# A change to a kernel

A Trainium2 kernel in raw Bass. Each change is traced through the code before it is run; then its result is given, and at the end why.

## The inputs

From the reference program:

~~~python
kernel_name = 'mk_xattn_ffn_d2_seqx_r4_f005d8'
~~~

The reference program's inputs, by name, type and shape:

~~~text
x: float32 [4, 512, 512]
ctx_1024: float32 [4, 512, 256]
L0_xattn_Wq: float32 [512, 2048]
L0_xattn_Wk: float32 [256, 2048]
L0_xattn_Wv: float32 [256, 2048]
L0_xattn_Wo: float32 [2048, 512]
L0_xattn_gq: float32 [128]
L0_xattn_gk: float32 [128]
L0_ffn_SU_ug: float32 [512]
L0_ffn_SU_dp: float32 [2048]
L0_ffn_Wscale_ug: float32 [4096]
L0_ffn_Wscale_dp: float32 [512]
L0_ffn_W_up: float32 [2048, 512]
L0_ffn_W_gate: float32 [2048, 512]
L0_ffn_W_down: float32 [512, 2048]
L1_xattn_in_proj_w: float32 [512, 256]
L1_xattn_conv_w: float32 [512, 4]
L1_xattn_conv_b: float32 [512]
L1_xattn_x_proj_w: float32 [48, 512]
L1_xattn_dt_proj_w: float32 [512, 16]
L1_xattn_dt_proj_b: float32 [512]
L1_xattn_A_log: float32 [512, 16]
L1_xattn_D: float32 [512]
L1_ffn_Wr: float32 [16, 512]
L1_ffn_bias: float32 [16]
L1_ffn_Wg: float32 [16, 512, 256]
L1_ffn_Wu: float32 [16, 512, 256]
L1_ffn_Wd: float32 [16, 256, 512]
L1_ffn_sWg: float32 [512, 256]
L1_ffn_sWu: float32 [512, 256]
L1_ffn_sWd: float32 [256, 512]
~~~

## The kernel

This version passes the check below. Parts that the changes do not touch are left out, as marked.

~~~python
from contextlib import ExitStack
import concourse.bass as bass
from concourse import mybir
F32 = mybir.dt.float32
F32R = mybir.dt.float32r
ALU = mybir.AluOpType
ACT = mybir.ActivationFunctionType
AX_X = mybir.AxisListType.X
P = 128
B = 4
S = 512
TB = S // P
DIM = 512
KD = DIM // P
CD = 256
KC = CD // P
# ... lines 17 to 19 left out
    def __init__(self, eng, sem, base=0):
        self.eng, self.sem, self.base, self.n = eng, sem, base, 0
# ... lines 22 to 39 left out
    def sb(self, name, shape, dt=F32):
        return self.stack.enter_context(self.nc.sbuf_tensor(f"{self.stage}_{name}", shape, dt))
# ... lines 42 to 46 left out
    def ps(self, name, shape, dt=F32):
        return self.stack.enter_context(self.nc.psum_tensor(f"{self.stage}_{name}", shape, dt))
    def sem(self, name):
        self.sems.append(self.nc.alloc_semaphore(f"{self.stage}_{name}"))
        return self.sems[-1]
# ... lines 52 to 56 left out
def split_product(pe, out, lhs, rhs, start, stop):
    (lh, ll), (rh, rl) = lhs, rhs
    pe.matmul(out, lh, rh, start=start, stop=False)
    pe.matmul(out, lh, rl, start=False, stop=False)
    return pe.matmul(out, ll, rh, start=False, stop=stop)
# ... lines 62 to 72 left out
def stage_norm(nc, stage, xs, xT, ident, x=None, ctx=None, ctxT=None, rowsout=None):
    with Scope(nc, stage) as m:
        ident_sb = m.sb("ident", [P, P])
        normed = [m.sb(f"normed{i}", [P, TB, DIM]) for i in range(2)]
# ... lines 77 to 85 left out
        s_ident = m.sem("ident_in")
        s_x = [m.sem(f"x_in{b}") for b in range(B)]
        s_dve = m.sem("dve_steps")
        s_normed, s_tr, s_hi, s_lo = m.sem("normed"), m.sem("transposed"), m.sem("hi"), m.sem("lo")
# ... lines 90 to 195 left out
def stage_attention(nc, xs, xT, ctxT, Wq, Wk, Wv, Wo, gq, gk, W_gate, W_up, guT, ident):
    D = P
# ... lines 198 to 202 left out
    scale = D ** -0.5
# ... lines 204 to 210 left out
    with Scope(nc, "att") as m:
        ident_sb = m.sb("ident", [P, P])
# ... lines 213 to 281 left out
        with m.block() as block:
# ... lines 283 to 480 left out
            def _(act):
# ... lines 482 to 484 left out
                def q_parts(j, h):
                    bank = ps_w[(2, 0)[h]]
                    act.wait_ge(s_q, 2 * j + h + 1)
                    act.copy(qT[:, 0, h, :], bank[:, :]).then_inc(s_qhi, 1)
                    act.activation(qsq[:, h, :], bank[:, :], ACT.Square).then_inc(s_qsq, 1)
                def kt_hi(j, h):
                    act.wait_ge(s_kt, 2 * j + h + 1)
                    act.activation(kT[:, 0, h, :], ps_w[1 + h][:, :], ACT.Copy, scale=gain[:, 0:1]).then_inc(s_kthi, 1)
                def v_hi(j, half):
                    act.wait_ge(s_v, 2 * j + half + 1)
                    act.copy(v[:, 0, 2 * half:2 * half + 2, :], ps_w[half][:, :]).then_inc(s_vhi, 1)
                def exp(i, n):
                    act.wait_ge(s_max, 8 * i + n + 1)
                    act.activation(probs[:, n, :], ps_s[n % 2][:, :], ACT.Exp, bias=bias[:, n:n + 1],
                                   scale=rq[:, n:n + 1], accum_out=sums[:, n:n + 1]).then_inc(s_exp, 1)
                def pt_hi(i, b, h, k):
                    n = (TB + 1) * h + k
                    act.wait_ge(s_pt, TURNS * i + n + 1)
                    act.copy(pT[:, 0, k, :], ps_pt[(b + n) % 2][:, :, :]).then_inc(s_pthi, 1)
                def ffn_hi(hp, i, b):
                    act.wait_ge(s_pt, TURNS * i + TB + 1)
                    act.wait_ge(s_fst, 16 * (i + 1))
                    act.copy(fT[:, 0, :, :], ps_pt[(b + TB) % 2][:, :, :]).then_inc(s_fhi, 1)
                def o_hi(i, h):
                    act.wait_ge(s_pv, 2 * i + h + 1)
                    act.copy(oT[:, 0, h, :], ps_o[:, :]).then_inc(s_ohi, 1)
# ... lines 511 to 617 left out
            def _(dve):
                def split_w(own, hp, cols):
                    dve.wait_ge(s_raw, 48 * (hp + 1))
                    own.after(dve.tensor_copy(w[:, 0, cols], raw[:, cols]))
                    dve.tensor_tensor(w[:, 1, cols], raw[:, cols], w[:, 0, cols].bitcast(F32),
# ... lines 623 to 645 left out
                def scale_k(j):
                    dve.wait_ge(s_rk, j + 1)
                    for n in range(TB * HP):
                        t, h = divmod(n, HP)
# ... lines 650 to 659 left out
                def v_lo(j, half):
                    dve.wait_ge(s_vhi, 2 * j + half + 1)
                    rows = slice(2 * half, 2 * half + 2)
                    dve.tensor_tensor(v[:, 1, rows, :], ps_w[half][:, :].rearrange("p (a n) -> p a n", a=2),
# ... lines 664 to 693 left out
                dve.scalar_tensor_tensor(gain[:, :], gains[:, 0:1], scale, gains[:, 1:2], ALU.mult,
# ... lines 695 to 778 left out
STATES = 16
RANK = 16
ET = DIM // P
def stage_prep(nc, xs, uT0, hs, wdT, W_down, Wscale_dp, SU, ctxT, in_proj, conv_w, conv_b, x_proj, dt_proj, dt_bias,
               u_d, delta_d, du_d, bc_d, ident, had):
    INTER = W_down.shape[1]
    NB = INTER // P
    AG = NB // KD
    DN = KD * AG
    LEVELS = NB.bit_length() - 1
    assert LEVELS % 2 == 0
# ... lines 790 to 796 stand in the diff
        had_r = m.sb("had", [P, P], F32R)
# ... lines 798 to 804 stand in the diff
        dt_raw = m.sb("dt_raw", [P, ET, RANK])
        inT = m.sb("inT", [P, 2, KC, DIM], F32R)
        xT = m.sb("xT", [P, ET, NX])
        dtT = m.sb("dtT", [RANK, DIM])
# ... lines 809 to 811 left out
        cx = [m.sb(f"cx{i}", [P, 2, KC, S], F32R) for i in range(2)]
        conv = [m.sb(f"conv{i}", [P, S]) for i in range(CONVS)]
        us = [m.sb(f"u{i}", [P, ET, S]) for i in range(US)]
        dbl = m.sb("dbl", [NX, S])
        mag = m.sb("mag", [P, ET, S])
        soft = m.sb("soft", [P, ET, S])
        relu = [m.sb(f"relu{i}", [P, ET, S]) for i in range(2)]
        du = m.sb("du", [P, ET, S])
# ... lines 820 to 823 left out
        newton = m.sb("newton", [P, TB])
        rstd = m.sb("rstd", [P, TB])
# ... lines 826 to 837 stand in the diff
        s_dr, s_dout, s_bf = m.sem("down_rotated"), m.sem("down_out"), m.sem("butterflies")
        s_wst = m.sem("down_stored")
        s_t, s_te, s_tl = m.sem("turned"), m.sem("turned_out"), m.sem("turned_lo")
        s_cx = [m.sem(f"cx_in{i}") for i in range(2)]
        s_x, s_conv, s_u, s_dve = m.sem("x"), m.sem("conv"), m.sem("u"), m.sem("dve_steps")
# ... lines 843 to 849 stand in the diff
        with m.block() as block:
# ... lines 851 to 857 stand in the diff
                    sp.dma_start(cx[b % 2][:, :, :, :].bitcast(F32), ctxT[b]).then_inc(s_cx[b % 2], 16)
                def store_u(b):
                    sp.wait_ge(s_u, ET * (b + 1))
# ... lines 861 to 919 stand in the diff
            @block.tensor
            def _(pe):
                def turn_down(n):
# ... lines 923 to 974 stand in the diff
                def step_size(b, t):
                    n = b * ET + t
                    if t == 0:
# ... lines 978 to 1035 stand in the diff
                    if t == 0:
                        act.wait_ge(s_rs, 1)
                    if t >= 2:
                        act.wait_ge(s_tr, t - 1)
                    act.activation(normed[t % 2], xs[:, t, :], ACT.Identity, bias=shift[:, t:t + 1],
                                   scale=rstd[:, t:t + 1]).then_inc(s_nrm, 1)
# ... lines 1042 to 1060 stand in the diff
                    if b >= US and t == 0:
                        act.wait_ge(s_ust[b % US], 16 * (b // US))
                        act.wait_ge(s_du, b - US + 1)
                    act.activation(us[b % US][:, t, :], conv[n % CONVS][:, :], ACT.Silu, bias=cb[:, t:t + 1]).then_inc(s_u, 1)
# ... lines 1065 to 1071 stand in the diff
                    n = b * ET + t
                    act.wait_ge(s_z, n + 1)
                    if b and t == 0:
# ... lines 1075 to 1081 stand in the diff
                    act.wait_ge(s_mag, ET * (b + 1))
                    act.activation(mag[:, :, :], mag[:, :, :], ACT.Exp, scale=-1.0).then_inc(s_ex, 1)
                def softplus(b):
                    act.wait_ge(s_ex, b + 1)
                    if b:
                        act.wait_ge(s_delta, b)
                    if b < B - 1:
                        act.activation(soft[:, :, :], mag[:, :, :], ACT.Ln, bias=1.0).then_inc(s_soft, 1)
# ... lines 1090 to 1144 stand in the diff
                        for two, op in ((0, ALU.add), (1, ALU.subtract)):
                            pool.tensor_tensor(d_v[:, :, two, :], s_v[:, :, 0, :], s_v[:, :, 1, :], op).then_inc(s_bf, 1)
            @block.vector
            def _(dve):
                own = Steps(dve, s_dve)
                def spread():
# ... lines 1151 to 1156 left out
                    own.after(dve.tensor_scalar(var_eps[:, :], meanvar[:, :, 1], LN_EPS, None, ALU.add))
                    newton_rsqrt(dve, own, rstd[:, :], var_eps[:, :], guess[:, :], newton[:, :])
                    dve.scalar_tensor_tensor(shift[:, :], meanvar[:, :, 0], -1.0, rstd[:, :], ALU.mult,
# ... lines 1160 to 1166 stand in the diff
                        dve.tensor_scalar(hs[:, 0, k, :], had_f[:, :], su[:, k:k + 1], None, ALU.mult).then_inc(s_hs, 1)
# ... lines 1168 to 1188 stand in the diff
                        ins = dve.scalar_tensor_tensor(c[:, j:S], x[:, 0:S - j], taps[:, t, i:i + 1], c[:, j:S], ALU.mult, ALU.add)
                        if j < TAPS - 1:
                            own.after(ins)
# ... lines 1192 to 1240 stand in the diff
    BLOCKS = INTER // P
    ALL = B * BLOCKS
    CHUNK = 4
    UNITS = BLOCKS * ET
    GU, ROWS, RING, BANKS = 3, 3, 4, 2
    DELTAS, DUS = 6, 8
    LAG = CHUNK - 1
    SC = DIM ** -0.5
    assert BLOCKS == STATES
    def unit(q):
        p, k = divmod(q, UNITS)
# ... lines 1252 to 1256 left out
    with Scope(nc, "mix") as m:
        ident_sb = m.sb("ident", [P, P])
# ... lines 1259 to 1271 left out
        work = [m.sb(f"work{i}", [P, DIM]) for i in range(2)]
        normT = m.sb("normT", [P, KD, S])
        uT = [uT0, m.sb("uT1", [P, 2, KD, S], F32R)]
        gu = [m.sb(f"gu{i}", [P, 2, 2, KD, P], F32R) for i in range(GU)]
        wd = [m.sb(f"wd{i}", [P, CHUNK, DIM]) for i in range(2)]
        sil = [m.sb(f"sil{i}", [P, S]) for i in range(2)]
        hT = [m.sb(f"hT{i}", [P, CHUNK, S]) for i in range(2)]
        delta = [m.sb(f"delta{i}", [P, S]) for i in range(DELTAS)]
        du = [m.sb(f"du{i}", [P, S]) for i in range(DUS)]
# ... lines 1281 to 1283 left out
        ps_g = [m.ps(f"gate{i}", [P, S]) for i in range(2)]
        ps_u = m.ps("up", [P, S])
        ps_y = m.ps("down", [P, DIM])
        state = [m.ps(f"state{i}", [P, S]) for i in range(BANKS)]
        spare = [m.ps(f"spare{i}", [P, DIM]) for i in range(2)]
# ... lines 1289 to 1302 left out
        s_nrm, s_tr, s_nT = m.sem("normed"), m.sem("transposed"), m.sem("transposed_out")
        s_rot, s_rhi, s_rlo = m.sem("rotated"), m.sem("rotated_hi"), m.sem("rotated_lo")
        s_skip, s_yd = m.sem("skipped"), m.sem("skip_added")
        s_z, s_gat, s_gt, s_res = m.sem("z_done"), m.sem("gated"), m.sem("gated_turned"), m.sem("res_done")
        with m.block() as block:
            @block.sync
            def _(sp):
# ... lines 1310 to 1317 left out
                def load_rows(g):
                    b, n = divmod(g, STATES)
                    if g >= ROWS:
                        sp.wait_ge(s_term, (g - ROWS + 1) * ET)
                    for j in range(2):
                        src = bc_d[b, j * STATES + n:j * STATES + n + 1, :]
# ... lines 1324 to 1326 left out
                def load_delta(i):
                    if i >= DELTAS:
                        sp.wait_ge(s_decay, last_unit(i - DELTAS) + 1)
                    sp.dma_start(delta[i % DELTAS][:, :], delta_d[i // ET, :, i % ET, :]).then_inc(s_delta[i % DELTAS], 16)
                def load_du(i):
                    if i >= DUS:
                        sp.wait_ge(s_drive, last_unit(i - DUS) + 1)
                    sp.dma_start(du[i % DUS][:, :], du_d[i // ET, :, i % ET, :]).then_inc(s_du[i % DUS], 16)
# ... lines 1335 to 1348 left out
                sp.dma_start(wsc[:, :], Wscale_ug.rearrange("(n p) -> p n", p=P), allow_slow_non_contiguous=True).then_inc(s_const, 16)
                sp.dma_start(sud[:, :], SU_dp.rearrange("(n p) -> p n", p=P), allow_slow_non_contiguous=True).then_inc(s_const, 16)
# ... lines 1351 to 1353 left out
                sp.dma_start(ident_sb[:, :], ident).then_inc(s_const, 16)
                sp.dma_start(d[:, :], skip.rearrange("(t p) -> p t", p=P), allow_slow_non_contiguous=True).then_inc(s_const, 16)
# ... lines 1356 to 1361 left out
                for s in range(ALL):
                    b, j = divmod(s, BLOCKS)
# ... lines 1364 to 1386 left out
            def _(pe):
                def gate(n):
                    b, j = divmod(n, BLOCKS)
                    w, x = gu[n % GU], uT[b % 2]
                    pe.wait_ge(s_gu[n % GU], 16 * (n // GU + 1))
                    if j == 0 and b:
                        pe.wait_ge(s_rlo, KD * b)
                    if n >= 2:
                        pe.wait_ge(s_silu, n - 1)
                    for k in range(KD):
                        mm = split_product(pe, ps_g[n % 2][:, :], (w[:, 0, 0, k, :], w[:, 0, 1, k, :]),
                                           (x[:, 0, k, :], x[:, 1, k, :]), k == 0, k == KD - 1)
                    mm.then_inc(s_gate, 1)
                def up(n):
# ... lines 1401 to 1403 left out
                    for k in range(KD):
                        mm = split_product(pe, ps_u[:, :], (w[:, 1, 0, k, :], w[:, 1, 1, k, :]),
                                           (x[:, 0, k, :], x[:, 1, k, :]), k == 0, k == KD - 1)
                    mm.then_inc(s_up, 1)
                def down(n):
                    c, t = divmod(n, TB)
# ... lines 1410 to 1415 left out
                    for k in range(CHUNK):
                        mm = pe.matmul(ps_y[:, :], hT[c % 2][:, k, tok], wd[c % 2][:, k, :], start=(k == 0), stop=(k == CHUNK - 1))
                    mm.then_inc(s_y, 1)
                def turn(b, t):
                    pe.wait_ge(s_nrm, TB * (b - 1) + t + 1)
                    if t >= 2:
                        pe.wait_ge(s_nT, TB * (b - 1) + t - 1)
                    elif b >= 2:
                        pe.wait_ge(s_rlo, KD * (b - 1))
                        if b >= 3:
                            pe.wait_ge(s_res, TB * (b - 2))
                    for k in range(KD):
                        tr = pe.transpose(spare[t % 2][:, k * P:(k + 1) * P], work[t % 2][:, k * P:(k + 1) * P], ident_sb[:, :])
                    tr.then_inc(s_tr, 1)
                def rotate(b, o):
                    if o < 2:
                        pe.wait_ge(s_nT, TB * b)
                    else:
                        pe.wait_ge(s_rlo, KD * (b - 1) + o - 1)
                    for k in range(KD):
                        g = 0 if hadamard_sign(k, o) > 0 else 1
                        mm = pe.matmul(spare[o % 2][:, :], hs[:, g, k, :], normT[:, k, :], start=(k == 0), stop=(k == KD - 1))
                    mm.then_inc(s_rot, 1)
                def turn_gated(b, t):
                    if t == 0:
                        pe.wait_ge(s_gat, ET * (b + 1))
                    if t < 2:
                        if b + 2 < B:
                            pe.wait_ge(s_rlo, KD * (b + 2))
                        elif b:
# ... lines 1446 to 1448 left out
                    for e in range(ET):
                        tr = pe.transpose(spare[t % 2][:, e * P:(e + 1) * P], y[b % 2][e][:, t * P:(t + 1) * P], ident_sb[:, :])
                    tr.then_inc(s_gt, 1)
# ... lines 1452 to 1456 left out
                for s in range(ALL):
                    b, j = divmod(s, BLOCKS)
# ... lines 1459 to 1463 left out
                    if b + 1 < B:
                        if j == 4:
                            turn(b + 1, 0)
                            turn(b + 1, 1)
                        if j == 5:
                            turn(b + 1, 2)
# ... lines 1470 to 1490 left out
            def _(act):
                def decay(q):
# ... lines 1493 to 1502 left out
                    act.activation(state[q % BANKS][:, :], delta[i % DELTAS][:, :], ACT.Exp,
                                   scale=a[:, t, n:n + 1]).then_inc(s_decay, 1)
                def silu(n):
# ... lines 1506 to 1509 left out
                    act.activation(sil[n % 2][:, :], ps_g[n % 2][:, :], ACT.Silu, scale=wsc[:, at:at + 1]).then_inc(s_silu, 1)
                def norm(b, t):
                    if t == 0:
                        act.wait_ge(s_rs, b)
                    if t >= 2:
                        act.wait_ge(s_tr, TB * (b - 1) + t - 1)
                    elif b >= 2:
                        act.wait_ge(s_yd, ET * (b - 2) + t + 3)
                    act.activation(work[t % 2][:, :], xs[:, b * TB + t, :], ACT.Identity, bias=shift[:, t:t + 1],
                                   scale=rstd[:, t:t + 1]).then_inc(s_nrm, 1)
                def turned(b, t):
# ... lines 1521 to 1523 left out
                    act.copy(normT[:, :, t * P:(t + 1) * P],
                             spare[t % 2][:, :].rearrange("p (k n) -> p k n", k=KD)).then_inc(s_nT, 1)
                def rotated(b, o):
                    act.wait_ge(s_rot, KD * (b - 1) + o + 1)
                    if b >= 2:
                        act.wait_ge(s_up, BLOCKS * (b - 1))
                    act.activation(uT[b % 2][:, 0, o, :], spare[o % 2][:, :], ACT.Copy, scale=SC).then_inc(s_rhi, 1)
                def z(b, t):
# ... lines 1532 to 1540 left out
                    act.activation(work[t % 2][:, :], xs[:, b * TB + t, :], ACT.Silu, bias=shift[:, c:c + 1],
                                   scale=rstd[:, c:c + 1]).then_inc(s_z, 1)
# ... lines 1543 to 1703 left out
                def rotated_lo(b, o):
                    dve.wait_ge(s_rhi, KD * (b - 1) + o + 1)
                    dve.scalar_tensor_tensor(uT[b % 2][:, 1, o, :], spare[o % 2][:, :], SC,
                                             uT[b % 2][:, 0, o, :].bitcast(F32), ALU.mult, ALU.subtract).then_inc(s_rlo, 1)
# ... lines 1708 to 1775 left out
def stage_shared_router(nc, xs, x, xT, gate_w, up_w, down_w, Wr, bias, ident, iota, before, token, plan):
    N = B * TB
# ... lines 1778 to 1786 left out
        ident_sb = m.sb("ident", [P, P])
        iota_sb = m.sb("iota", [P, P])
        before_sb = m.sb("before", [P, P])
# ... lines 1790 to 1826 left out
        pair = m.ps("pair", [P, 2, N, EXPERTS])
# ... lines 1828 to 1830 left out
        ps_t = bank[:, 0:KD * EXPERTS].rearrange("p (k e) -> p k e", k=KD)
        ps_l = bank[:, 0:N * EXPERTS].rearrange("p (n e) -> p n e", n=N)
        ps_s = bank[:, 0:EVEN]
        ps_c, ps_r = pair[:, 0, :, :], pair[:, 1, :, :]
        s_in = m.sem("in")
        s_t, s_whi, s_wlo, s_l = m.sem("turned"), m.sem("w_hi"), m.sem("w_lo"), m.sem("logits_done")
        s_st = m.sem("stored")
# ... lines 1838 to 2070 left out
        ident_sb = m.sb("ident", [P, P])
# ... lines 2072 to 2076 left out
        xT = [m.sb(f"xT{i}", [P, 2, KD, P], F32R) for i in range(2)]
# ... lines 2078 to 2080 left out
        ps_x = [m.ps(f"x{i}", [P, KD, P]) for i in range(2)]
# ... lines 2082 to 2096 left out
        s_st = m.sem("stored")
# ... lines 2098 to 2271 left out
        s_first, s_sum, s_st = m.sem("first_added"), m.sem("summed"), m.sem("stored")
# ... lines 2273 to 2310 left out
    normT = scratch("normT", (B, P, 2, KD, S))
# ... lines 2312 to 2314 left out
    u_d, delta_d, du_d = (scratch(n, (B, P, ET, S)) for n in ("u_d", "delta_d", "du_d"))
    bc_d = scratch("bc_d", (B, 2 * STATES, S))
# ... lines 2317 to 2326 left out
            uT0 = f.sb("uT0", [P, 2, KD, S], F32R)
            hs = f.sb("hs", [P, 2, KD, P])
# ... lines 2329 to 2365 left out
~~~

## The check

Each version is built for the chip and then run in the instruction-level simulator with its race detector on. The run must end, and the outputs must be finite and agree with the reference within bounds. A version can fail by a data race, a semaphore race, a deadlock, NaN or inf, wrong values, a read of memory that it has not written, or a refusal by the build. The simulator fills memory that was never written with NaN and refuses most reads of bytes that still belong to an earlier tile.

## Change 1, to the kernel above

~~~diff
--- before.py
+++ after.py
@@ -790,7 +790,7 @@
     NX = RANK + 2 * STATES
     TAPS = conv_w.shape[1]
     SC = DIM ** -0.5
-    CONVS, US = 4, 3
+    CONVS, US, WR = 4, 3, 3
     with Scope(nc, "prep") as m:
         ident_sb = m.sb("ident", [P, P])
         had_f = m.sb("had_f", [P, P])
@@ -798,7 +798,7 @@
         su = m.sb("su", [P, KD])
         dscale = m.sb("dscale", [P, KD])
         dsc = m.sb("dsc", [P, KD])
-        wraw = [m.sb(f"wraw{k}", [P, INTER]) for k in range(KD)]
+        wraw = [m.sb(f"wraw{k}", [P, INTER]) for k in range(WR)]
         dT = m.sb("dT", [P, 2, 2, DIM], F32R)
         half = m.sb("half", [P, INTER])
         x_raw = m.sb("x_raw", [NX, DIM])
@@ -826,12 +826,12 @@
         shift = m.sb("shift", [P, TB])
         in_raw = relu[0][:, :, 0:CD]
         normed = [relu[1][:, i, :] for i in range(2)]
-        normT = soft
-        ps_x = [m.ps(f"x{i}", [P, S]) for i in range(3)]
+        normT = m.sb("normT", [P, KD, S])
+        ps_x = [m.ps(f"x{i}", [P, S]) for i in range(2)]
         ps_d = m.ps("dbl_ps", [P, S])
         ps_z = [m.ps(f"z{i}", [P, S]) for i in range(2)]
-        turned = [m.ps(f"turned{i}", [P, DIM]) for i in range(2)]
-        s_dsin, s_ident, s_hin, s_su, s_in = (m.sem(f"{n}_in") for n in ("dscale", "ident", "had", "su", "weights"))
+        ps_t, ps_r, ps_n = m.ps("down_turned", [P, DIM]), m.ps("down_rotated", [P, DIM]), m.ps("first_turned", [P, DIM])
+        s_dsin, s_ident, s_hin, s_su, s_in, s_iin = (m.sem(f"{n}_in") for n in ("dscale", "ident", "had", "su", "weights", "in_proj"))
         s_had, s_hs, s_dsc = m.sem("had_rounded"), m.sem("had_signed"), m.sem("dscale_done")
         s_wraw = [m.sem(f"wraw_in{k}") for k in range(KD)]
         s_ws, s_dt, s_dhi, s_dlo = m.sem("w_scaled"), m.sem("down_turned"), m.sem("down_hi"), m.sem("down_lo")
@@ -843,7 +843,8 @@
         s_d, s_dbl = m.sem("dbl_made"), m.sem("dbl_copied")
         s_z, s_mag, s_relu = m.sem("z"), m.sem("mag_done"), m.sem("relu_done")
         s_ex, s_soft, s_delta, s_du = m.sem("exp_done"), m.sem("ln_done"), m.sem("delta_done"), m.sem("du_done")
-        s_st = [m.sem(f"stored_{n}") for n in ("bc", "delta", "du")]
+        s_bcst, s_dust = m.sem("stored_bc"), m.sem("stored_du")
+        s_dst = [m.sem(f"stored_delta{i}") for i in range(2)]
         s_ust = [m.sem(f"stored_u{i}") for i in range(US)]
         s_rs, s_nrm, s_tr, s_nT = m.sem("rstd_done"), m.sem("normed"), m.sem("transposed"), m.sem("transposed_out")
         s_rot, s_rhi, s_rlo = m.sem("rotated"), m.sem("rotated_hi"), m.sem("rotated_lo")
@@ -851,7 +852,9 @@
             @block.sync
             def _(sp):
                 def load_down(k):
-                    sp.dma_start(wraw[k][:, :], W_down[k * P:(k + 1) * P, :]).then_inc(s_wraw[k], 16)
+                    if k >= WR:
+                        sp.wait_ge(s_wst, 16 * (k - WR + 1))
+                    sp.dma_start(wraw[k % WR][:, :], W_down[k * P:(k + 1) * P, :]).then_inc(s_wraw[k], 16)
                 def load_ctx(b):
                     if b >= 2:
                         sp.wait_ge(s_x, ET * (b - 1))
@@ -861,59 +864,60 @@
                     sp.dma_start(u_d[b], us[b % US][:, :, :]).then_inc(s_ust[b % US], 16)
                 def store_bc(b):
                     sp.wait_ge(s_dbl, b + 1)
-                    sp.dma_start(bc_d[b], dbl[RANK:NX, :]).then_inc(s_st[0], 16)
+                    sp.dma_start(bc_d[b], dbl[RANK:NX, :]).then_inc(s_bcst, 16)
                 def store_delta(b):
                     sp.wait_ge(s_delta, b + 1)
-                    sp.dma_start(delta_d[b], relu[b % 2][:, :, :]).then_inc(s_st[1], 16)
+                    sp.dma_start(delta_d[b], relu[b % 2][:, :, :]).then_inc(s_dst[b % 2], 16)
                     sp.wait_ge(s_du, b + 1)
-                    sp.dma_start(du_d[b], du[:, :, :]).then_inc(s_st[2], 16)
+                    sp.dma_start(du_d[b], du[:, :, :]).then_inc(s_dust, 16)
                 def store_last_delta(t):
                     sp.wait_ge(s_delta, B + t)
-                    sp.dma_start(delta_d[B - 1, :, t, :], relu[(B - 1) % 2][:, t, :]).then_inc(s_st[1], 16)
+                    sp.dma_start(delta_d[B - 1, :, t, :], relu[(B - 1) % 2][:, t, :]).then_inc(s_dst[(B - 1) % 2], 16)
                     sp.wait_ge(s_du, B + t)
-                    sp.dma_start(du_d[B - 1, :, t, :], du[:, t, :]).then_inc(s_st[2], 16)
+                    sp.dma_start(du_d[B - 1, :, t, :], du[:, t, :]).then_inc(s_dust, 16)
                 def store_down(k):
                     sp.wait_ge(s_bf, 2 * LEVELS * (k + 1))
                     sp.dma_start(wdT[:, :, k * P:(k + 1) * P],
-                                 wraw[k][:, :].rearrange("p (a n) -> p a n", n=P)).then_inc(s_wst, 16)
-                load_down(0)
-                sp.dma_start(dscale[:, :], Wscale_dp.rearrange("(k p) -> p k", p=P), allow_slow_non_contiguous=True).then_inc(s_dsin, 16)
+                                 wraw[k % WR][:, :].rearrange("p (a n) -> p a n", n=P)).then_inc(s_wst, 16)
+                sp.dma_start(in_raw, in_proj.rearrange("(t p) d -> p t d", p=P)).then_inc(s_iin, 16)
+                sp.dma_start(ident_sb[:, :], ident).then_inc(s_ident, 16)
                 sp.dma_start(had_f[:, :], had).then_inc(s_hin, 16)
                 sp.dma_start(su[:, :], SU.rearrange("(k p) -> p k", p=P), allow_slow_non_contiguous=True).then_inc(s_su, 16)
-                sp.dma_start(ident_sb[:, :], ident).then_inc(s_ident, 16)
-                load_down(1)
-                sp.dma_start(in_raw, in_proj.rearrange("(t p) d -> p t d", p=P)).then_inc(s_in, 16)
-                load_down(2)
+                sp.dma_start(dscale[:, :], Wscale_dp.rearrange("(k p) -> p k", p=P), allow_slow_non_contiguous=True).then_inc(s_dsin, 16)
+                load_down(0)
                 sp.dma_start(x_raw[:, :], x_proj).then_inc(s_in, 16)
                 sp.dma_start(dt_raw[:, :, :], dt_proj.rearrange("(t p) r -> p t r", p=P)).then_inc(s_in, 16)
+                load_ctx(0)
                 sp.dma_start(taps[:, :, :], conv_w.rearrange("(t p) r -> p t r", p=P)).then_inc(s_in, 16)
                 sp.dma_start(cb[:, :], conv_b.rearrange("(t p) -> p t", p=P), allow_slow_non_contiguous=True).then_inc(s_in, 16)
                 sp.dma_start(db[:, :], dt_bias.rearrange("(t p) -> p t", p=P), allow_slow_non_contiguous=True).then_inc(s_in, 16)
-                load_down(3)
-                load_ctx(0)
+                load_down(1)
                 load_ctx(1)
+                load_down(2)
                 load_ctx(2)
                 store_u(0)
                 store_down(0)
                 store_bc(0)
                 load_ctx(3)
+                load_down(3)
                 store_u(1)
+                store_down(1)
                 store_bc(1)
-                store_down(1)
                 store_delta(0)
                 store_u(2)
+                store_bc(2)
                 store_down(2)
-                store_bc(2)
                 store_delta(1)
                 store_u(3)
-                store_down(3)
                 store_bc(3)
                 store_delta(2)
+                store_down(3)
                 for t in range(ET):
                     store_last_delta(t)
-                sp.wait_ge(s_st[0], 16 * B)
-                for q in s_st[1:]:
-                    sp.wait_ge(q, 16 * (B - 1 + ET))
+                sp.wait_ge(s_bcst, 16 * B)
+                sp.wait_ge(s_dst[0], 16 * B // 2)
+                sp.wait_ge(s_dst[1], 16 * (B // 2 - 1 + ET))
+                sp.wait_ge(s_dust, 16 * (B - 1 + ET))
                 for i in range(US):
                     sp.wait_ge(s_ust[i], 16 * len(range(i, B, US)))
                 sp.wait_ge(s_wst, 16 * KD)
@@ -923,52 +927,69 @@
                     k, g = divmod(n, AG)
                     if g == 0:
                         pe.wait_ge(s_ws, k + 1)
-                    if n >= 2:
-                        pe.wait_ge(s_dlo, n - 1)
+                    if n:
+                        pe.wait_ge(s_dlo, n)
                     for i in range(KD):
                         a = g * KD + i
-                        tr = pe.transpose(turned[n % 2][:, i * P:(i + 1) * P], wraw[k][:, a * P:(a + 1) * P], ident_sb[:, :])
+                        tr = pe.transpose(ps_t[:, i * P:(i + 1) * P], wraw[k % WR][:, a * P:(a + 1) * P], ident_sb[:, :])
                     tr.then_inc(s_dt, 1)
                 def rotate_down(n):
                     pe.wait_ge(s_dlo, n + 1)
-                    if n >= 2:
-                        pe.wait_ge(s_dout, n - 1)
-                    pe.matmul(ps_z[n % 2][:, :], had_r[:, :], dT[:, n % 2, 0, :], start=True, stop=False)
-                    pe.matmul(ps_z[n % 2][:, :], had_r[:, :], dT[:, n % 2, 1, :], start=False, stop=True).then_inc(s_dr, 1)
+                    if n:
+                        pe.wait_ge(s_dout, n)
+                    pe.matmul(ps_r[:, :], had_r[:, :], dT[:, n % 2, 0, :], start=True, stop=False)
+                    pe.matmul(ps_r[:, :], had_r[:, :], dT[:, n % 2, 1, :], start=False, stop=True).then_inc(s_dr, 1)
                 def turn(t):
                     pe.wait_ge(s_nrm, t + 1)
-                    if t >= 2:
-                        pe.wait_ge(s_nT, t - 1)
+                    if t:
+                        pe.wait_ge(s_nT, t)
                     for k in range(KD):
-                        tr = pe.transpose(ps_x[t % 2][:, k * P:(k + 1) * P], normed[t % 2][:, k * P:(k + 1) * P], ident_sb[:, :])
+                        tr = pe.transpose(ps_n[:, k * P:(k + 1) * P], normed[t % 2][:, k * P:(k + 1) * P], ident_sb[:, :])
                     tr.then_inc(s_tr, 1)
                 def rotate(o):
                     if o == 0:
                         pe.wait_ge(s_hs, 2 * KD)
                         pe.wait_ge(s_nT, TB)
-                    if o == KD - 1:
-                        pe.wait_ge(s_rlo, 1)
+                    else:
+                        pe.wait_ge(s_rlo, o)
                     for k in range(KD):
                         g = 0 if hadamard_sign(k, o) > 0 else 1
-                        mm = pe.matmul(ps_x[o % 3][:, :], hs[:, g, k, :], normT[:, k, :], start=(k == 0), stop=(k == KD - 1))
+                        mm = pe.matmul(ps_n[:, :], hs[:, g, k, :], normT[:, k, :], start=(k == 0), stop=(k == KD - 1))
                     mm.then_inc(s_rot, 1)
+                def turn_input(k):
+                    if k:
+                        pe.wait_ge(s_tl, k)
+                    for t in range(ET):
+                        tr = pe.transpose(ps_d[:, t * P:(t + 1) * P], in_raw[:, t, k * P:(k + 1) * P], ident_sb[:, :])
+                    tr.then_inc(s_t, 1)
+                def turn_rank():
+                    pe.wait_ge(s_in, 16 * 5)
+                    pe.wait_ge(s_tl, KC)
+                    for t in range(ET):
+                        tr = pe.transpose(ps_d[:, t * NX:(t + 1) * NX], x_raw[:, t * P:(t + 1) * P], ident_sb[0:NX, 0:NX])
+                    tr.then_inc(s_t, 1)
+                def turn_dt():
+                    pe.wait_ge(s_te, KC + 1)
+                    for t in range(ET):
+                        tr = pe.transpose(ps_d[0:RANK, t * P:(t + 1) * P], dt_raw[:, t, :], ident_sb[:, :])
+                    tr.then_inc(s_t, 1)
                 def channels(n):
                     b, t = divmod(n, ET)
                     if t == 0:
                         pe.wait_ge(s_cx[b % 2], 16 * (b // 2 + 1))
-                    if n >= 3:
-                        pe.wait_ge(s_conv, n - 2)
-                    elif n == 0:
-                        pe.wait_ge(s_rlo, KD)
+                    if n >= 2:
+                        pe.wait_ge(s_conv, n - 1)
                     cols = slice(t * P, (t + 1) * P)
                     for k in range(KC):
-                        mm = split_product(pe, ps_x[n % 3][:, :], (inT[:, 0, k, cols], inT[:, 1, k, cols]),
+                        mm = split_product(pe, ps_x[n % 2][:, :], (inT[:, 0, k, cols], inT[:, 1, k, cols]),
                                            (cx[b % 2][:, 0, k, :], cx[b % 2][:, 1, k, :]), k == 0, k == KC - 1)
                     mm.then_inc(s_x, 1)
                 def low_rank(b):
                     pe.wait_ge(s_u, ET * (b + 1))
                     if b:
                         pe.wait_ge(s_dbl, b)
+                    else:
+                        pe.wait_ge(s_te, KC + 2)
                     for t in range(ET):
                         mm = pe.matmul(ps_d[0:NX, :], xT[:, t, :], us[b % US][:, t, :], start=(t == 0), stop=(t == ET - 1))
                     mm.then_inc(s_d, 1)
@@ -978,58 +999,47 @@
                         pe.wait_ge(s_dbl, b + 1)
                     if n >= 2:
                         pe.wait_ge(s_relu, n - 1)
-                    else:
-                        pe.wait_ge(s_dout, DN)
                     pe.matmul(ps_z[n % 2][:, :], dtT[:, t * P:(t + 1) * P], dbl[0:RANK, :], start=True,
                               stop=True).then_inc(s_z, 1)
                 pe.wait_ge(s_ident, 16)
-                for t in range(TB):
-                    turn(t)
+                pe.wait_ge(s_iin, 16)
+                turn_input(0)
+                turn(0)
+                turn_input(1)
+                turn(1)
+                turn(2)
                 turn_down(0)
+                turn_rank()
+                turn(3)
+                turn_dt()
+                pe.wait_ge(s_had, 1)
+                rotate_down(0)
                 turn_down(1)
-                pe.wait_ge(s_had, 1)
-                for n in range(DN):
-                    rotate_down(n)
-                    if n + 2 < DN:
-                        turn_down(n + 2)
-                    if n in (1, 4, 7, 10):
-                        rotate((n - 1) // 3)
-                    if n == 5:
-                        pe.wait_ge(s_in, 16 * 6)
-                        for t in range(ET):
-                            tr = pe.transpose(ps_d[:, t * P:(t + 1) * P], in_raw[:, t, 0:P], ident_sb[:, :])
-                        tr.then_inc(s_t, 1)
-                    if n == 8:
-                        pe.wait_ge(s_tl, 1)
-                        for t in range(ET):
-                            tr = pe.transpose(ps_d[:, t * P:(t + 1) * P], in_raw[:, t, P:2 * P], ident_sb[:, :])
-                        tr.then_inc(s_t, 1)
-                    if n == 11:
-                        pe.wait_ge(s_tl, KC)
-                        for t in range(ET):
-                            tr = pe.transpose(ps_d[:, t * NX:(t + 1) * NX], x_raw[:, t * P:(t + 1) * P], ident_sb[0:NX, 0:NX])
-                        tr.then_inc(s_t, 1)
-                    if n == 13:
-                        pe.wait_ge(s_te, KC + 1)
-                        for t in range(ET):
-                            tr = pe.transpose(ps_d[0:RANK, t * P:(t + 1) * P], dt_raw[:, t, :], ident_sb[:, :])
-                        tr.then_inc(s_t, 1)
-                    if n >= DN - 3:
-                        channels(n - (DN - 3))
-                pe.wait_ge(s_te, KC + 2)
-                for n in range(3, 6):
-                    channels(n)
-                for b in range(B):
-                    for n in range(ET * b + 6, ET * b + 10):
-                        if n < B * ET:
-                            channels(n)
-                        if n == ET * b + 6:
+                pe.wait_ge(s_tl, KC)
+                channels(0)
+                channels(1)
+                rotate_down(1)
+                turn_down(2)
+                for s in range((B + 1) * ET):
+                    b, t = divmod(s - ET, ET)
+                    if b >= 0:
+                        if t == 0:
                             low_rank(b)
-                        if n == ET * b + 7:
+                            if b:
+                                rotate(b - 1)
+                        if t == 1:
                             step_size(b, 0)
+                        if t == 2:
                             step_size(b, 1)
-                    step_size(b, 2)
-                    step_size(b, 3)
+                            step_size(b, 2)
+                        if t == 3:
+                            step_size(b, 3)
+                    if s + 2 < DN:
+                        channels(s + 2)
+                        rotate_down(s + 2)
+                    if s + 3 < DN:
+                        turn_down(s + 3)
+                rotate(KD - 1)
             @block.scalar
             def _(act):
                 def norm(t):
@@ -1042,19 +1052,19 @@
                 def norm_out(t):
                     act.wait_ge(s_tr, t + 1)
                     act.copy(normT[:, :, t * P:(t + 1) * P],
-                             ps_x[t % 2][:, :].rearrange("p (k n) -> p k n", k=KD)).then_inc(s_nT, 1)
+                             ps_n[:, :].rearrange("p (k n) -> p k n", k=KD)).then_inc(s_nT, 1)
                 def rotated(o):
                     act.wait_ge(s_rot, o + 1)
-                    act.activation(uT0[:, 0, o, :], ps_x[o % 3][:, :], ACT.Copy, scale=SC).then_inc(s_rhi, 1)
+                    act.activation(uT0[:, 0, o, :], ps_n[:, :], ACT.Copy, scale=SC).then_inc(s_rhi, 1)
                 def down_hi(n):
                     act.wait_ge(s_dt, n + 1)
                     if n >= 2:
                         act.wait_ge(s_dr, n - 1)
-                    act.copy(dT[:, n % 2, 0, :], turned[n % 2][:, :]).then_inc(s_dhi, 1)
+                    act.copy(dT[:, n % 2, 0, :], ps_t[:, :]).then_inc(s_dhi, 1)
                 def down_out(n):
                     k, g = divmod(n, AG)
                     act.wait_ge(s_dr, n + 1)
-                    act.copy(wraw[k][:, g * DIM:(g + 1) * DIM], ps_z[n % 2][:, :]).then_inc(s_dout, 1)
+                    act.copy(wraw[k % WR][:, g * DIM:(g + 1) * DIM], ps_r[:, :]).then_inc(s_dout, 1)
                 def u(b, t):
                     n = b * ET + t
                     act.wait_ge(s_conv, n + 1)
@@ -1065,7 +1075,7 @@
                 def low_rank(b):
                     act.wait_ge(s_d, b + 1)
                     if b:
-                        act.wait_ge(s_st[0], 16 * b)
+                        act.wait_ge(s_bcst, 16 * b)
                         act.wait_ge(s_z, ET * b)
                     act.copy(dbl[:, :], ps_d[0:NX, :]).then_inc(s_dbl, 1)
                 def parts(b, t):
@@ -1075,7 +1085,7 @@
                         act.wait_ge(s_soft, b)
                     act.activation(mag[:, t, :], ps_z[n % 2][:, :], ACT.Abs, bias=db[:, t:t + 1]).then_inc(s_mag, 1)
                     if b >= 2 and t == 0:
-                        act.wait_ge(s_st[1], 16 * (b - 1))
+                        act.wait_ge(s_dst[b % 2], 16 * (b // 2))
                         act.wait_ge(s_du, b - 1)
                     act.activation(relu[b % 2][:, t, :], ps_z[n % 2][:, :], ACT.Relu, bias=db[:, t:t + 1]).then_inc(s_relu, 1)
                 def decline(b):
@@ -1090,55 +1100,60 @@
                     else:
                         for t in range(ET):
                             act.activation(soft[:, t, :], mag[:, t, :], ACT.Ln, bias=1.0).then_inc(s_soft, 1)
-                for t in range(TB + 1):
-                    if t < TB:
-                        norm(t)
-                    if t:
-                        norm_out(t - 1)
+                def input_hi(k):
+                    act.wait_ge(s_t, k + 1)
+                    act.copy(inT[:, 0, k, :], ps_d[:, :]).then_inc(s_te, 1)
+                norm(0)
+                norm(1)
+                input_hi(0)
+                norm_out(0)
+                norm_out(1)
+                input_hi(1)
+                norm(2)
+                norm_out(2)
                 down_hi(0)
+                act.wait_ge(s_t, KC + 1)
+                act.copy(xT[:, :, :], ps_d[:, 0:ET * NX].rearrange("p (t n) -> p t n", t=ET)).then_inc(s_te, 1)
+                norm(3)
+                act.wait_ge(s_t, KC + 2)
+                act.copy(dtT[:, :], ps_d[0:RANK, :]).then_inc(s_te, 1)
+                down_out(0)
                 down_hi(1)
-                for n in range(DN):
-                    down_out(n)
-                    if n + 2 < DN:
-                        down_hi(n + 2)
-                    if n in (2, 5, 8, 11):
-                        rotated((n - 2) // 3)
-                    if n == 6:
-                        act.wait_ge(s_t, 1)
-                        act.copy(inT[:, 0, 0, :], ps_d[:, :]).then_inc(s_te, 1)
-                    if n == 9:
-                        act.wait_ge(s_t, 2)
-                        act.copy(inT[:, 0, 1, :], ps_d[:, :]).then_inc(s_te, 1)
-                    if n == 11:
-                        act.wait_ge(s_t, KC + 1)
-                        act.copy(xT[:, :, :], ps_d[:, 0:ET * NX].rearrange("p (t n) -> p t n", t=ET)).then_inc(s_te, 1)
-                    if n == 13:
-                        act.wait_ge(s_t, KC + 2)
-                        act.copy(dtT[:, :], ps_d[0:RANK, :]).then_inc(s_te, 1)
-                for b in range(B):
-                    u(b, 0)
-                    u(b, 1)
-                    if b:
-                        for t in range(ET):
-                            parts(b - 1, t)
-                    u(b, 2)
-                    u(b, 3)
-                    if b:
-                        decline(b - 1)
-                    low_rank(b)
-                    if b:
-                        softplus(b - 1)
-                for t in range(ET):
-                    parts(B - 1, t)
-                decline(B - 1)
-                softplus(B - 1)
+                norm_out(3)
+                down_out(1)
+                down_hi(2)
+                for s in range((B + 1) * ET):
+                    b, t = divmod(s - ET, ET)
+                    if b >= 0:
+                        if t == 0:
+                            low_rank(b)
+                            if b:
+                                rotated(b - 1)
+                        if t == 1:
+                            parts(b, 0)
+                        if t == 2:
+                            parts(b, 1)
+                            parts(b, 2)
+                        if t == 3:
+                            parts(b, 3)
+                    if s < B * ET:
+                        u(s // ET, s % ET)
+                    if s + 2 < DN:
+                        down_out(s + 2)
+                    if s + 3 < DN:
+                        down_hi(s + 3)
+                    if b >= 0 and t == 3:
+                        decline(b)
+                        if b == B - 1:
+                            rotated(KD - 1)
+                        softplus(b)
             @block.gpsimd
             def _(pool):
                 for k in range(KD):
                     pool.wait_ge(s_dout, AG * (k + 1))
                     for level in range(LEVELS):
                         width = P << level
-                        pair = (wraw[k], half) if level % 2 == 0 else (half, wraw[k])
+                        pair = (wraw[k % WR], half) if level % 2 == 0 else (half, wraw[k % WR])
                         s_v, d_v = (x[:, :].rearrange("p (g two w) -> p g two w", two=2, w=width) for x in pair)
                         if k + level:
                             pool.wait_ge(s_bf, 2 * (LEVELS * k + level))
@@ -1160,7 +1175,7 @@
                                              ALU.mult).then_inc(s_rs, 1)
                 def scale_down(k):
                     dve.wait_ge(s_wraw[k], 16)
-                    dve.tensor_scalar(wraw[k][:, :], wraw[k][:, :], dsc[:, k:k + 1], None, ALU.mult).then_inc(s_ws, 1)
+                    dve.tensor_scalar(wraw[k % WR][:, :], wraw[k % WR][:, :], dsc[:, k:k + 1], None, ALU.mult).then_inc(s_ws, 1)
                 def signed_hadamard():
                     dve.wait_ge(s_su, 16)
                     for k in range(KD):
@@ -1168,21 +1183,23 @@
                         dve.tensor_scalar(hs[:, 1, k, :], had_f[:, :], su[:, k:k + 1], -1.0, ALU.mult, ALU.mult).then_inc(s_hs, 1)
                 def down_lo(n):
                     dve.wait_ge(s_dhi, n + 1)
-                    dve.tensor_tensor(dT[:, n % 2, 1, :], turned[n % 2][:, :], dT[:, n % 2, 0, :].bitcast(F32),
+                    dve.tensor_tensor(dT[:, n % 2, 1, :], ps_t[:, :], dT[:, n % 2, 0, :].bitcast(F32),
                                       ALU.subtract).then_inc(s_dlo, 1)
                 def rotated_lo(o):
                     dve.wait_ge(s_rhi, o + 1)
-                    dve.scalar_tensor_tensor(uT0[:, 1, o, :], ps_x[o % 3][:, :], SC, uT0[:, 0, o, :].bitcast(F32),
+                    dve.scalar_tensor_tensor(uT0[:, 1, o, :], ps_n[:, :], SC, uT0[:, 0, o, :].bitcast(F32),
                                              ALU.mult, ALU.subtract).then_inc(s_rlo, 1)
                 def input_lo(k):
                     dve.wait_ge(s_te, k + 1)
                     dve.tensor_tensor(inT[:, 1, k, :], ps_d[:, :], inT[:, 0, k, :].bitcast(F32), ALU.subtract).then_inc(s_tl, 1)
                 def convolve(b, t):
                     n = b * ET + t
+                    if n == 0:
+                        dve.wait_ge(s_in, 16 * 5)
                     dve.wait_ge(s_x, n + 1)
                     if n >= CONVS:
                         dve.wait_ge(s_u, n - CONVS + 1)
-                    c, x = conv[n % CONVS], ps_x[n % 3]
+                    c, x = conv[n % CONVS], ps_x[n % 2]
                     own.after(dve.tensor_scalar(c[:, :], x[:, :], taps[:, t, TAPS - 1:TAPS], None, ALU.mult))
                     for j in range(1, TAPS):
                         i = TAPS - 1 - j
@@ -1192,49 +1209,48 @@
                     ins.then_inc(s_conv, 1)
                 def step_sizes(b):
                     delta = relu[b % 2]
-                    if b:
-                        dve.wait_ge(s_st[2], 16 * b)
                     if b < B - 1:
                         dve.wait_ge(s_soft, b + 1)
                         dve.tensor_tensor(delta[:, :, :], delta[:, :, :], soft[:, :, :], ALU.add).then_inc(s_delta, 1)
                         dve.wait_ge(s_delta, b + 1)
+                        if b:
+                            dve.wait_ge(s_dust, 16 * b)
                         dve.tensor_tensor(du[:, :, :], delta[:, :, :], us[b % US][:, :, :], ALU.mult).then_inc(s_du, 1)
                     else:
                         for t in range(ET):
                             dve.wait_ge(s_soft, b + t + 1)
                             dve.tensor_tensor(delta[:, t, :], delta[:, t, :], soft[:, t, :], ALU.add).then_inc(s_delta, 1)
                             dve.wait_ge(s_delta, b + t + 1)
+                            if t == 0:
+                                dve.wait_ge(s_dust, 16 * b)
                             dve.tensor_tensor(du[:, t, :], delta[:, t, :], us[b % US][:, t, :], ALU.mult).then_inc(s_du, 1)
                 spread()
+                dve.wait_ge(s_hin, 16)
+                dve.tensor_copy(had_r[:, :], had_f[:, :]).then_inc(s_had, 1)
+                signed_hadamard()
                 dve.wait_ge(s_dsin, 16)
                 dve.tensor_scalar(dsc[:, :], dscale[:, :], INTER ** -0.5, None, ALU.mult).then_inc(s_dsc, 1)
                 dve.wait_ge(s_dsc, 1)
+                input_lo(0)
                 scale_down(0)
-                dve.wait_ge(s_hin, 16)
-                dve.tensor_copy(had_r[:, :], had_f[:, :]).then_inc(s_had, 1)
-                signed_hadamard()
-                for n in range(DN):
-                    down_lo(n)
-                    if n == 0:
-                        scale_down(1)
-                    if n == 3:
-                        scale_down(2)
-                    if n == 6:
-                        scale_down(3)
-                    if n in (2, 5, 8, 11):
-                        rotated_lo((n - 2) // 3)
-                    if n == 7:
-                        input_lo(0)
-                    if n == 10:
-                        input_lo(1)
+                input_lo(1)
+                down_lo(0)
+                down_lo(1)
                 for s in range(B * ET):
-                    convolve(s // ET, s % ET)
-                    if s == 9:
-                        step_sizes(0)
-                    if s == 13:
-                        step_sizes(1)
+                    b, t = divmod(s, ET)
+                    convolve(b, t)
+                    if s + 2 < DN:
+                        down_lo(s + 2)
+                    if (s + 3) % AG == 0 and (s + 3) // AG < KD:
+                        scale_down((s + 3) // AG)
+                    if b >= 2 and t == 1:
+                        rotated_lo(b - 2)
+                    if b >= 2 and t == ET - 1:
+                        step_sizes(b - 2)
                 step_sizes(B - 2)
+                rotated_lo(2)
                 step_sizes(B - 1)
+                rotated_lo(KD - 1)
 EXPERTS = 16
 def stage_mix(nc, xs, uT0, hs, guT, wdT, Wscale_ug, SU_dp, A_log, skip, u_d, delta_d, du_d, bc_d, ident):
     INTER = SU_dp.shape[0]
~~~

### Trace

1. Hunks in order.
- WR=3; `wraw` goes from 4 to 3 slots. `normT` gets its own [P,KD,S] buffer instead of aliasing `soft`. PSUM is re-split: `ps_x` 2, `ps_d` 1, `ps_z` 2, and `ps_t`, `ps_r`, `ps_n` one each.
- `s_iin` is new; `s_st` becomes `s_bcst`, `s_dust` and `s_dst[2]`.
- SP: `load_down` gains a slot wait, and the load and store order changes.
- PE: down, first-norm and channel work are interleaved in a 20-trip loop, with new waits per bank.
- ACT and DVE: matching reorder. Pool: `wraw[k % WR]`. `step_sizes` moves its du wait.

2. Sizes. BLOCKS == STATES makes INTER 2048, taking SU_dp's rows as W_down's width; so NB=16, AG=4, DN=16, LEVELS=4. One `wraw` slot is 2048·4 = 8192 bytes per partition, and `normT` is 4·512·4 = 8192, so SBUF is unchanged. PSUM is 2+1+2+3 = 8 banks, as 3+1+2+2 was. `normT` stays F32 beside the F32 `hs`, so the matmul dtypes are unchanged.

3. Do the PSUM names `down_turned` and `down_rotated` clash with the semaphores of those names? They come from different allocators, `psum_tensor` and `alloc_semaphore`. The Trainium skill does not say more; no printed line refuses them.

4. Prelude order. PE: input0, turn0, input1 (s_tl≥1), turn1 (s_nT≥1), turn2 (s_nT≥2), down0 (s_ws≥1), rank (s_tl≥2), turn3 (s_nrm≥4), dt (s_te≥3). ACT: norm0, norm1, hi0, out0, out1, hi1, norm2, out2, down_hi0, xT copy, norm3, dtT copy. PE turn2 needs norm2, which follows out1 and hi1; turn1 and input1 precede both. PE turn3 needs norm3, which follows the xT copy; that needs s_t≥3 from `turn_rank`, issued before turn3. `input_lo(0)` on DVE precedes `scale_down(0)` and needs only s_te≥1. No cycle.
 Next: rotate_down0 needs s_dlo≥1, and ACT's down_out0 then follows. turn_down1 feeds down_hi1, then `down_lo(1)`. rotate_down1 needs s_dlo≥2 and s_dout≥1, both available. turn_down2 feeds down_hi2.

5. Banks.
- `ps_t`: `pe.wait_ge(s_dlo, n)` follows the DVE read of n-1, itself after ACT's.
- `ps_r`: s_dout≥n covers the only reader.
- `ps_n`: turn t waits s_nT≥t; rotate 0 waits s_nT≥4; rotate o waits s_rlo≥o, and DVE reads after ACT via s_rhi.
- `ps_x`: channels n waits s_conv≥n-1, so conv n-2 has finished with that bank.
- `ps_d`: input1 waits s_tl≥1, rank s_tl≥2, dt s_te≥3, low_rank 0 s_te≥4.
- `ps_z`: the dropped s_dout wait guarded rotations that now go to `ps_r`, and channels' dropped s_rlo wait guarded rotations that now go to `ps_n`.

6. Steady loop, trip s=0. channels2 needs conv0; DVE conv0 needs s_x≥1 and s_in≥80, and s_in has exactly five loads: x_raw, dt_raw, taps, cb, db. rotate_down2 needs s_dlo≥3 from DVE trip 0, which uses down_hi2 from the prelude. At s=1, turn_down4 needs s_ws≥2; (1+3)%4=0 gives `scale_down(1)` in DVE trip 1 after down_lo3, which does not need turn_down4. ACT trip 1 makes down_out3, so s_dout is 4 and Pool k=0 starts. Scales 2 and 3 fall at s=5 and s=9.

7. Does slot 0 reuse block? DVE trip 9 waits for `s_wraw[3]`. SP reaches load_down(3) after s_u≥4, s_bf≥8, s_dbl≥1 (ACT trip 4) and s_x≥8 (PE trip 5), all earlier. It waits s_wst≥16 while only store_down(0) has been issued, so only that store can meet it. The Trainium skill's DMA page says the full 16 means the data has landed, so slot 0 is free. Stores 1 to 3 are issued later. `store_down(0)` waits eight butterfly increments, so Pool has finished with `wraw[0]` as well; level 3 writes back into it.

8. Middle trips. s=4: low_rank0 needs s_u≥4 from ACT trip 3. s=5: step 0 needs s_dbl≥1 from ACT trip 4. s=6: step 2 needs s_relu≥1 from parts(0,0), in ACT trip 5. s=7: step 3 needs s_relu≥2 from trip 6. The first `relu[0]` write follows ACT's s_t≥2, after both `in_raw` reads; `relu[1]`'s follows s_tr≥4, after the last `normed` read.
 s=8: ACT low_rank1 needs s_bcst≥16 and s_z≥4; store_bc(0) lies behind only early items. rotate0 there leads to rotated0, and rotated_lo0 at DVE s=9. rotate1 at s=12 needs s_rlo≥1, which is met.

9. Could softplus and step_sizes interlock? softplus1 at ACT s=11 needs s_delta≥1 from step_sizes(0) at DVE s=11, whose conv11 needs PE trip 9 and u7, and whose down_lo13 needs ACT trip 10. u12 needs s_du≥1 and s_ust[0]≥16, both reachable. parts(2,0) at ACT s=13 needs s_dst[0]≥16; SP reaches store_delta(0) after store_bc(1), which needs only s_dbl≥2 from ACT trip 8. softplus2 at s=15 needs s_delta≥2, incremented before the moved s_dust wait, so that move cannot block it. parts(3,0) at s=17 needs s_dst[1]≥16 and s_du≥2; SP first passes store_down(2), s_bf≥24, from down_out11 at s=9.

10. Tail. DVE step_sizes(2) needs s_soft≥3 and s_dust≥32; rotated_lo2 needs rotated2 at ACT s=16. PE rotate3 then has s_rlo≥3, ACT rotated3 proceeds, softplus3 finds s_delta≥3, DVE step_sizes(3) runs and rotated_lo3 ends. No wait points backwards.

11. Moved du wait: it still precedes the first `du` write. For the last batch only t==0 waits, at 48, covering all three whole-buffer stores; later columns were not stored since. The `relu` add needs no du store.
 Final counts: s_bcst 64; s_dst[0] 32 from stores 0 and 2; s_dst[1] 16·5; s_dust 16·7. These match the issued stores. Each `s_dst` slot has one store in flight when ACT waits on it, so no mixed increments meet that wait.

12. Remaining reads: `cb` on ACT follows s_conv, hence DVE's s_in wait; `db` follows s_z, hence PE's. `xT` and `dtT` are guarded by s_te≥4, and `inT` by s_tl≥2. `spread` is partly left out, but its printed tail touches no altered buffer.

13. Weighing: no fault was found. The riskiest new access is load_down(3) into `wraw[0]`, closed by `sp.wait_ge(s_wst, 16 * (k - WR + 1))`. The next is the single `ps_n` bank, closed by s_nT and s_rlo. The forecast is that the version passes.

Verdict before the run: it passes the check (chance of passing: 88 in 100).

### Result

The version passed the check. It also gave the right result on a Trainium2 chip.

## Why change 1 passed

A near version failed with a semaphore race:

~~~text
SemaphoreRace: SP (I-6137) increments semaphore 140:prep_stored_delta from 16 to 32 and is not ordered after Activation (I-6742)'s wait for it >= 16, which can be met by SP (I-6127) (incremented it to 16) and also by this update: on hardware the wait may pass after either.
~~~

From that version to this one (the hunks that bear on the fault; 3 others are left out):

~~~diff
--- before.py
+++ after.py
@@ -844,5 +844,6 @@
         s_z, s_mag, s_relu = m.sem("z"), m.sem("mag_done"), m.sem("relu_done")
         s_ex, s_soft, s_delta, s_du = m.sem("exp_done"), m.sem("ln_done"), m.sem("delta_done"), m.sem("du_done")
-        s_st = [m.sem(f"stored_{n}") for n in ("bc", "delta", "du")]
+        s_bcst, s_dust = m.sem("stored_bc"), m.sem("stored_du")
+        s_dst = [m.sem(f"stored_delta{i}") for i in range(2)]
         s_ust = [m.sem(f"stored_u{i}") for i in range(US)]
         s_rs, s_nrm, s_tr, s_nT = m.sem("rstd_done"), m.sem("normed"), m.sem("transposed"), m.sem("transposed_out")
@@ -864,15 +865,15 @@
                 def store_bc(b):
                     sp.wait_ge(s_dbl, b + 1)
-                    sp.dma_start(bc_d[b], dbl[RANK:NX, :]).then_inc(s_st[0], 16)
+                    sp.dma_start(bc_d[b], dbl[RANK:NX, :]).then_inc(s_bcst, 16)
                 def store_delta(b):
                     sp.wait_ge(s_delta, b + 1)
-                    sp.dma_start(delta_d[b], relu[b % 2][:, :, :]).then_inc(s_st[1], 16)
+                    sp.dma_start(delta_d[b], relu[b % 2][:, :, :]).then_inc(s_dst[b % 2], 16)
                     sp.wait_ge(s_du, b + 1)
-                    sp.dma_start(du_d[b], du[:, :, :]).then_inc(s_st[2], 16)
+                    sp.dma_start(du_d[b], du[:, :, :]).then_inc(s_dust, 16)
                 def store_last_delta(t):
                     sp.wait_ge(s_delta, B + t)
-                    sp.dma_start(delta_d[B - 1, :, t, :], relu[(B - 1) % 2][:, t, :]).then_inc(s_st[1], 16)
+                    sp.dma_start(delta_d[B - 1, :, t, :], relu[(B - 1) % 2][:, t, :]).then_inc(s_dst[(B - 1) % 2], 16)
                     sp.wait_ge(s_du, B + t)
-                    sp.dma_start(du_d[B - 1, :, t, :], du[:, t, :]).then_inc(s_st[2], 16)
+                    sp.dma_start(du_d[B - 1, :, t, :], du[:, t, :]).then_inc(s_dust, 16)
                 def store_down(k):
                     sp.wait_ge(s_bf, 2 * LEVELS * (k + 1))
@@ -1084,5 +1086,5 @@
                     act.activation(mag[:, t, :], ps_z[n % 2][:, :], ACT.Abs, bias=db[:, t:t + 1]).then_inc(s_mag, 1)
                     if b >= 2 and t == 0:
-                        act.wait_ge(s_st[1], 16 * (b - 1))
+                        act.wait_ge(s_dst[b % 2], 16 * (b // 2))
                         act.wait_ge(s_du, b - 1)
                     act.activation(relu[b % 2][:, t, :], ps_z[n % 2][:, :], ACT.Relu, bias=db[:, t:t + 1]).then_inc(s_relu, 1)
@@ -1213,5 +1215,5 @@
                         dve.wait_ge(s_delta, b + 1)
                         if b:
-                            dve.wait_ge(s_st[2], 16 * b)
+                            dve.wait_ge(s_dust, 16 * b)
                         dve.tensor_tensor(du[:, :, :], delta[:, :, :], us[b % US][:, :, :], ALU.mult).then_inc(s_du, 1)
                     else:
~~~

The easiest place to break was the reuse of `relu[0]` by `parts(2, 0)`. ACT must know that `store_delta(0)` has landed. It waits `act.wait_ge(s_dst[b % 2], 16 * (b // 2))`, which is `s_dst[0]` ≥ 16.

The next increment of `s_dst[0]` comes from `store_delta(2)`. That store waits `s_delta` ≥ 3, which needs `softplus(2)`, queued on ACT behind this wait. So only store 0 can meet it. `s_dst[1]` holds likewise: the first `store_last_delta` needs `softplus(3)`, behind `parts(3, 0)`.

In the near version every delta store incremented `s_st[1]`. The message has Activation's wait for ≥ 16, SP's increment to 16 and SP's unordered increment from 16 to 32. These are likely `parts(2, 0)`, `store_delta(0)` and `store_delta(1)`. Store 1 needs `s_delta` ≥ 2, which depends neither on that ACT wait nor on the landing of store 0. The message states the rule; the Trainium skill's DMA page agrees, asking for one semaphore per in-flight slot.

The first kernel also shared `s_st[1]`. There `step_sizes(1)` waited for `s_st[2]` ≥ 16, the du store issued behind delta store 0, before raising `s_delta`. That likely kept the two delta stores apart. Change 1 moved this wait behind the add.

The trace in hindsight. The forecast was right. Step 11 decided it: "Each `s_dst` slot has one store in flight when ACT waits on it". It asserts this without the chain through `softplus` and `s_delta` that proves it, although step 9 places `parts(2,0)` at s=13 and softplus2 at s=15. Step 11 also checked the moved du wait only for `du` reuse and the add's own need, not for its effect on delta stores sharing a semaphore.



Step 2's INTER of 2048 is inferred from `SU_dp`, and step 12 rests partly on the left-out lines of `spread`. Step 3's doubt over equal PSUM and semaphore names, the queue order of steps 4 to 10, and the SBUF fit are settled by the pass; the result on the chip was right as well.

To carry over. When a change moves or drops a wait that kept two DMA stores on one semaphore apart, check each partial wait on that semaphore: the next increment must be ordered behind the wait or behind the increments that the wait counts, or each buffer slot needs its own semaphore.
